# A change to a kernel

A Trainium2 kernel in raw Bass. Each change is traced through the code before it is run; then its result is given, and at the end why.

## The inputs

From the reference program:

~~~python
kernel_name = 'mk_xattn_ffn_d1_seqx_r8_f7d4ae'
~~~

The reference program's inputs, by name, type and shape:

~~~text
x: float32 [64, 128, 128]
ctx_1024: float32 [64, 120, 128]
fside_1x1xSxS2_0: float32 [1, 1, 128, 120]
L0_xattn_Wq: float32 [1024, 128]
L0_xattn_Wk: float32 [1024, 128]
L0_xattn_Wv: float32 [1024, 128]
L0_xattn_Wp: float32 [128, 1024]
L0_ffn_gate_w: float32 [8, 128]
L0_ffn_w_gate: float32 [8, 512, 128]
L0_ffn_w_up: float32 [8, 512, 128]
L0_ffn_w_down: float32 [8, 128, 512]
~~~

## The kernel

This version passes the check below. Parts that the changes do not touch are left out, as marked.

~~~python
from contextlib import ExitStack
import concourse.bass as bass
from concourse import mybir
ALU = mybir.AluOpType
ACT = mybir.ActivationFunctionType
AX = mybir.AxisListType.X
F32 = mybir.dt.float32
F16 = mybir.dt.float16
U32 = mybir.dt.uint32
EPS = 1e-5
WSCALE = 16.0
FRONT = 5
DRAIN = 4
PV_LAG = 4
TURN_LAG = PV_LAG + 1
PROJ_LAG = PV_LAG + 2
def cross_attention_moe_kernel(nc, x, ctx_t, bias, wqkv_t, wp_t, gate_t, ffn_w, out):
    S, B, D = x.shape
    K = ctx_t.shape[2]
    HD = wqkv_t.shape[1] // 3
    PAIRS = wp_t.shape[1]
    H = 2 * PAIRS
    DH = HD // H
    GROUPS = 4
    GH = H // GROUPS
    GP = PAIRS // GROUPS
    E = gate_t.shape[1]
    I = ffn_w.shape[1] // (3 * E)
    CAP = S // E * 2
    WCH = ffn_w.shape[1] // B
    SCORE = float(D) ** -0.5 / (WSCALE * WSCALE)
    assert S == 128 and D == 128 and DH == 64 and B % 16 == 0 and CAP == 32
    QK = GP * (S + K)
    OW = DH + 1
    with ExitStack() as ctx:
        def sb(name, shape, dt):
            return ctx.enter_context(nc.sbuf_tensor(name, shape, dt))
        def sem(name):
            return ctx.enter_context(nc.semaphore(name))
        x_sb = sb("x_sb", [S, B, D], F32)
# ... lines 41 to 44 left out
        logits = sb("logits", [S, B, E], F32)
        ident = sb("ident", [128, 128], F32)
        ident_h = sb("ident_h", [128, 128], F16)
        iota = sb("iota", [128, 128], F32)
        gate_sb = sb("gate_sb", [D, E], F32)
# ... lines 50 to 53 left out
def attention(nc, v):
    x, ctx_t, bias, wqkv_t, wp_t, gate_t, ffn_w = (v[n] for n in (
        "x", "ctx_t", "bias", "wqkv_t", "wp_t", "gate_t", "ffn_w"))
    S, B, D, K, HD, H, DH, E = (v[n] for n in ("S", "B", "D", "K", "HD", "H", "DH", "E"))
    PAIRS, GROUPS, GH, GP, WCH, SCORE, QK, OW = (v[n] for n in (
        "PAIRS", "GROUPS", "GH", "GP", "WCH", "SCORE", "QK", "OW"))
    x_sb, xg_hi, xg_lo, ffn_hi, ffn_lo, logits, ident, ident_h, iota, gate_sb = (v[n] for n in (
        "x_sb", "xg_hi", "xg_lo", "ffn_hi", "ffn_lo", "logits", "ident", "ident_h", "iota", "gate_sb"))
    with ExitStack() as ctx:
        def sb(name, shape, dt):
            return ctx.enter_context(nc.sbuf_tensor(name, shape, dt))
        def two(name, shape, dt):
            return [sb(f"{name}{i}", shape, dt) for i in range(2)]
        def bank(name):
            return ctx.enter_context(nc.psum_tensor(name, [128, 512], F32))
        sem = v["sem"]
        w_hi = sb("w_hi", [D, 3 * HD], F16)
        w_lo = sb("w_lo", [D, 3 * HD], F16)
        wp_sb = sb("wp_sb", [2 * DH, PAIRS, D], F32)
        bias_sb = sb("bias_sb", [S, K], F32)
        half = sb("half", [128, 2], F32)
        ctx_f = two("ctx_f", [D, K], F32)
        ctx_hi = two("ctx_hi", [D, K], F16)
        ctx_lo = two("ctx_lo", [D, K], F16)
        wst = two("wst", [D, WCH], F32)
        wsc = sb("wsc", [D, WCH], F32)
        stats = sb("stats", [S, 2, 6], F32)
        mv = sb("mv", [S, 2, 2], F32)
        vpe = sb("vpe", [S, 2], F32)
        rstd = sb("rstd", [S, 2], F32)
        xn = sb("xn", [S, D], F32)
        xn_hi = sb("xn_hi", [S, D], F16)
        xn_lo = sb("xn_lo", [S, D], F16)
# ... lines 87 to 97 stand in the diff
        p_parts = [sb(f"p_parts{i}", [S, 2, GH, 128], F16) for i in range(GROUPS)]
        pT = [sb(f"pT{i}", [128, 2 * GH, S], F16) for i in range(GROUPS)]
        rsum = sb("rsum", [S, GH], F32)
        o_sb = two("o_sb", [S, GH, DH], F32)
# ... lines 102 to 123 stand in the diff
        pT_moved = [sem(f"pT_moved{i}") for i in range(GROUPS)]
        pv_written, o_ready = sem("pv_written"), sem("o_ready")
        oT_written, oT_ready = sem("oT_written"), sem("oT_ready")
        proj_written, x1_ready = sem("proj_written"), sem("x1_ready")
        logits_written, logits_ready = sem("logits_written"), sem("logits_ready")
        first, last = -1, B + DRAIN
        loop_end = B - 1
        assert (loop_end - FRONT) % 2 == 0
        def live(b):
            return not isinstance(b, int) or 0 <= b < B
        def upto(count):
            return min(count, B) if isinstance(count, int) else count
        def some(count):
            return not isinstance(count, int) or count > 0
        def alone(eng):
            eng.nop(nofuse=True)
# ... lines 140 to 147 left out
        def behind(t, g, k):
            return t - 1 + (g - k) // GROUPS, (g - k) % GROUPS
        block = ctx.enter_context(nc.Block())
        @block.sync
        def _(sp):
            def load_x(b, par):
                if some(b):
                    sp.wait_ge(loaded_xc, 32 * b)
                    alone(sp)
                sp.dma_start(x_sb[:, b, :], x[:, b, :]).then_inc(loaded_xc, 16)
                if some(b - 1):
                    sp.wait_ge(ctx_ready, b - 1)
                    alone(sp)
                sp.dma_start(ctx_f[par][:, :], ctx_t[:, b, :]).then_inc(loaded_xc, 16)
            def load_ffn(b, par):
# ... lines 163 to 168 left out
                sp.dma_start(wst[par][:, :], src).then_inc(loaded_ffn, 16)
            def turn(t, g):
# ... lines 171 to 173 left out
                if some(n - GROUPS + 1):
                    sp.wait_ge(pv_written, n - GROUPS + 1)
# ... lines 176 to 178 left out
            def slot(t, par):
                if live(t - 1):
                    turn(t, 0)
                if live(t + 2):
                    load_x(t + 2, par)
                if live(t - 1):
                    turn(t, 1)
                if live(t + 1):
                    load_ffn(t + 1, (par + 1) % 2)
# ... lines 188 to 191 left out
            slots(sp, slot, end=B + 1, loop_end=loop_end - 2)
        @block.gpsimd
        def _(pool):
            pool.memset(ident[:, :], 0.0).then_inc(pool_chain, 1)
            pool.memset(half[:, :], -0.5).then_inc(const_ready, 1)
            pool.memset(vpe[:, :], 1.0).then_inc(const_ready, 1)
            pool.memset(mv[:, :, :], 1.0).then_inc(const_ready, 1)
            for i in range(2):
                pool.memset(v_hi[i][:, :, DH:OW], 1.0).then_inc(const_ready, 1)
            for i in range(GROUPS):
                pool.memset(p_parts[i][:, :, :, K:], 0.0).then_inc(const_ready, 1)
            pool.wait_ge(pool_chain, 1)
            pool.affine_select(out=ident[:, :], in_=ident[:, :], compare_op=ALU.not_equal, fill=1.0,
                               base=0, pattern=[[-1, 128]], channel_multiplier=1).then_inc(const_ready, 1)
            pool.iota(iota[:, :], pattern=[[1, 128]], base=0, channel_multiplier=0,
# ... lines 207 to 219 stand in the diff
                    pool.wait_ge(probs_ready, n + 1)
                    if some(t - 1):
                        pool.wait_ge(pT_moved[g], 16 * (t - 1))
                    alone(pool)
                    pool.tensor_copy(p_parts[g][:, 0, :, 0:K], probs[g % 2][:, :, :]).then_inc(p_hi_ready, 1)
            def slot(t, par):
                c = chain(t)
# ... lines 227 to 233 stand in the diff
                pool.wait_ge(pool_chain, c[0])
                if some(upto(t + 1)):
                    pool.wait_ge(xn_ready, upto(t + 1))
                if some(t - 4):
                    pool.wait_ge(xn2_ready, t - 4)
                pool.tensor_tensor(rstd[:, :], vpe[:, :], half[:, :], ALU.pow).then_inc(rstd_ready, 1)
                if live(t + 1):
                    pool.wait_ge(loaded_xc, (t + 2) * 32)
                    if some(4 * t):
                        pool.wait_ge(v_written, 4 * t)
                    alone(pool)
                    pool.tensor_copy(ctx_hi[i][:, :], ctx_f[i][:, :]).then_inc(pool_chain, 1)
                if live(t):
                    if some(t):
                        pool.wait_ge(ffnw_ready, t)
                    pool.wait_ge(loaded_ffn, (t + 1) * 16)
# ... lines 250 to 256 stand in the diff
                                       ALU.subtract).then_inc(ctx_ready, 1)
                    pool.wait_ge(xn_ready, t + 2)
                    if some(t + 1):
                        pool.wait_ge(xT_written, t + 1)
                    alone(pool)
                    pool.tensor_copy(xn_hi[:, :], xn[:, :]).then_inc(pool_chain, 1)
# ... lines 263 to 269 stand in the diff
                    pool.tensor_copy(ffn_hi[:, at], wsc[:, :]).then_inc(pool_chain, 1)
                if live(t - 4):
                    pool.wait_ge(xn2_ready, t - 3)
# ... lines 273 to 279 stand in the diff
                if live(t - 4):
                    pool.wait_ge(pool_chain, c[5])
                    pool.tensor_tensor(xg_lo[:, t - 4, :], xn2[:, :], xg_hi[:, t - 4, :],
                                       ALU.subtract).then_inc(xg_ready, 1)
            def chain(t):
                def before(lag, each):
                    return each * (t - lag) if not isinstance(t, int) else each * min(max(t - lag, 0), B)
                c = 1 + (t + 1) + before(-1, 2) + before(0, 2) + before(4, 1)
                out = [c + 1]
                for batch in (t + 1, t, t + 1, t, t - 4):
                    out.append(out[-1] + (1 if live(batch) else 0))
                return out
            slots(pool, slot)
        @block.scalar
        def _(act):
            for loaded_part, at in weight_parts:
                act.dma_start(w_f[:, at], wqkv_t[:, at]).then_inc(loaded_part, 16)
            act.dma_start(bias_sb[:, :], bias).then_inc(loaded_b, 16)
            act.dma_start(wp_sb[:, :, :], wp_t).then_inc(loaded_b, 16)
            act.dma_start(gate_sb[:, :], gate_t).then_inc(loaded_b, 16)
            for loaded_part, at in weight_parts:
                act.wait_ge(loaded_part, 16)
                nc.scalar.activation(w_hi[:, at], w_f[:, at], ACT.Copy, scale=WSCALE).then_inc(w_hi_ready, 1)
            def step(t, par, g):
                n = 4 * (t - 1) + g
                tw, gw, pw = (t, g - 1, par) if g else (t - 1, GROUPS - 1, (par + 1) % 2)
                b4, g4 = behind(t, g, PROJ_LAG)
                if live(b4):
                    act.wait_ge(oT_written, 4 * b4 + g4 + 1)
                    if some(4 * b4 + g4 - 1):
# ... lines 310 to 347 stand in the diff
                        act.wait_ge(p_lo_ready, n - 1)
                    for i in range(GH):
                        e = nc.scalar.activation(probs[g % 2][:, i, :], neg[g % 2][:, i, :], ACT.Exp,
                                                 bias=negmax[g % 2][:, i:i + 1], scale=-1.0)
                    e.then_inc(probs_ready, 1)
            slots(act, lambda t, par: [step(t, par, g) for g in range(GROUPS)])
            step(last, last % 2, 0)
# ... lines 355 to 366 stand in the diff
                    dve.wait_ge(scores_written, n + 1)
                    if some(n - 1):
                        dve.wait_ge(probs_ready, n - 1)
                    alone(dve)
                    for i in range(GH):
                        r = nc.vector.tensor_tensor_reduce(
                            out=neg[g % 2][:, i, :], in0=bk_s[i % 2][:, (i // 2) * K:(i // 2 + 1) * K],
                            in1=bias_sb[:, :], scale=-SCORE, scalar=3.0e38, op0=ALU.add, op1=ALU.min,
# ... lines 375 to 400 stand in the diff
                    for k in [k for k, b in ((0, t + 1), (1, t - 4)) if live(b)]:
                        a = nc.vector.bn_aggr(mv[:, k, :], stats[:, k, :])
                    a.then_inc(stats_ready, 1)
                b1, g1 = behind(t, g, 1)
                if live(b1):
# ... lines 406 to 446 stand in the diff
                dve.wait_ge(w_hi_ready, i + 1)
                nc.vector.scalar_tensor_tensor(out=w_lo[:, at], in0=w_f[:, at], scalar=WSCALE, in1=w_hi[:, at],
                                               op0=ALU.mult, op1=ALU.subtract).then_inc(w_ready, 1)
            dve.wait_ge(loaded_b, 48)
            nc.vector.tensor_scalar(bias_sb[:, :], bias_sb[:, :], 1.0 / SCORE, None,
                                    ALU.mult).then_inc(bias_ready, 1)
            dve.wait_ge(bias_ready, 1)
            slots(dve, slot, first=first + 1)
        @block.tensor
        def _(pe):
            pe.wait_ge(const_ready, 11)
            pe.wait_ge(ident_h_ready, 1)
            def product(out, lhs, rhs, **kw):
                (lh, ll), (rh, rl) = lhs, rhs
                nc.tensor.matmul(out, lh, rh, start=True, stop=False)
                nc.tensor.matmul(out, ll, rh, start=False, stop=False)
                return nc.tensor.matmul(out, lh, rl, start=False, stop=True)
            def step(t, par, g):
# ... lines 465 to 481 stand in the diff
                    p2 = par
                    pe.wait_ge(pT_moved[g2], 16 * (b2 + 1))
                    pe.wait_ge(v_lo_ready, 4 * b2 + g2 + 1)
                    if some(4 * b2 + g2):
                        pe.wait_ge(o_ready, 4 * b2 + g2)
                    for i in range(GH):
                        h = GH * g2 + i
                        ph, pl = pT[g2][0:K, i, :], pT[g2][0:K, GH + i, :]
                        nc.tensor.matmul(bk_o[:, i * OW:(i + 1) * OW], ph, v_hi[p2][0:K, h, :], start=True, stop=False)
# ... lines 491 to 539 stand in the diff
                                                ident[:, :])
                    m.then_inc(oT_written, 1)
                b4, g4 = behind(t, g, PROJ_LAG)
                if live(b4):
                    if isinstance(b4, int) and b4 + g4 == 0:
                        pe.wait_ge(loaded_b, 48)
                    pe.wait_ge(oT_ready, 4 * b4 + g4 + 1)
                    if g4 == 0:
                        if some(b4):
                            pe.wait_ge(x1_ready, b4)
                    for j in range(GP):
# ... lines 551 to 563 stand in the diff
                            c = base + 2 * DH * (GP * g + j)
# ... lines 565 to 570 stand in the diff
    logits, ident, pick, gain, sem = (v[n] for n in ("logits", "ident", "pick", "gain", "sem"))
    R = B // 16
    used = [0]
    def part(*shape):
        size = 1
        for n in shape:
            size *= n
        used[0] += size
        names = "abcd"[:len(shape)]
        dims = dict(zip(names, shape))
        flat = scratch[:, used[0] - size:used[0]]
        if len(shape) == 1:
            return flat
        return flat.rearrange(f"p ({' '.join(names)}) -> p {' '.join(names)}", **dims)
    top, total, share = part(B), part(B), part(B)
    shifted, weights = part(B, E), part(B, E)
    aff = part(R, 4, 4, E)
    affT = part(R, S)
    vals, idx_f, idx_g, vals_T = (part(R, CAP) for _ in range(4))
    idx = part(R, CAP).bitcast(U32)
    regroup = part(4, 4, 4, E // 4)
    exp_ready, aff_ready, aff_written, chain = (sem(n) for n in (
        "exp_ready", "aff_ready", "aff_written", "routing_chain"))
    shifted_ready, regroup_ready = sem("shifted_ready"), sem("regroup_ready")
    idx_ready, idx_written = sem("idx_ready"), sem("idx_written")
    count = [0]
    flat = lambda a: a.rearrange("p a b -> p (a b)")
    def done(dve, instruction):
        count[0] += 1
        instruction.then_inc(chain, 1)
        dve.wait_ge(chain, count[0])
    def take(dve, k, first, end):
        at, back = slice(8 * k, 8 * (k + 1)), end - first - 1
        for r in range(first, end):
            if k:
                dve.wait_ge(chain, count[0] - back)
            nc.vector.max(vals[:, r, at], affT[:, r, :]).then_inc(chain, 1)
            count[0] += 1
        for r in range(first, end):
            dve.wait_ge(chain, count[0] - back)
            nc.vector.max_index(idx[:, r, at], vals[:, r, at], affT[:, r, :]).then_inc(chain, 1)
            count[0] += 1
        for r in range(first, end):
            dve.wait_ge(chain, count[0] - back)
            nc.vector.match_replace(out=affT[:, r, :], in_to_replace=vals[:, r, at],
                                    in_values=affT[:, r, :], imm_value=-1.0).then_inc(chain, 1)
# ... lines 617 to 621 left out
    def tokens(dve, call, first, end):
        quads = slice(4 * first, 4 * end)
        dve.wait_ge(chain, count[0])
# ... lines 625 to 632 left out
    with nc.Block() as block:
# ... lines 634 to 654 left out
        def _(dve):
# ... lines 656 to 658 left out
            nc.vector.tensor_tensor(shifted, logits[:, :, :], over_experts(top), ALU.subtract).then_inc(shifted_ready, 1)
# ... lines 660 to 662 left out
            for r in range(R):
                at = slice(16 * r, 16 * (r + 1))
# ... lines 665 to 675 left out
def experts(nc, v):
    S, B, D, E, I, CAP = (v[n] for n in ("S", "B", "D", "E", "I", "CAP"))
    x_sb, xg_hi, xg_lo, ffn_hi, ffn_lo, ident_h, iota, pick, gain, out, sem = (v[n] for n in (
        "x_sb", "xg_hi", "xg_lo", "ffn_hi", "ffn_lo", "ident_h", "iota", "pick", "gain", "out", "sem"))
# ... lines 680 to 683 left out
    UP, DOWN = E * I, 2 * E * I
    with ExitStack() as ctx:
        def sb(name, shape, dt):
            return ctx.enter_context(nc.sbuf_tensor(name, shape, dt))
        def two(name, shape, dt):
            return [sb(f"{name}{i}", shape, dt) for i in range(2)]
        def bank(name, dt=F32):
            return ctx.enter_context(nc.psum_tensor(name, [128, 2048 // mybir.dt.size(dt)], dt))
# ... lines 692 to 704 left out
        bk_y, bk_c, bk_x = bank("bk_y2"), bank("bk_c"), bank("bk_x2")
# ... lines 706 to 709 left out
        gate_written, up_written, down_written = sem("gate_written"), sem("up_written"), sem("down_written")
        silu_ready, hid_f_ready = sem("silu_ready"), sem("hid_f_ready")
        hid_hi_ready, hid_lo_ready = sem("hid_hi_ready"), sem("hid_lo_ready")
        y_f_ready, y_hi_ready, y_lo_ready = sem("y_f_ready"), sem("y_hi_ready"), sem("y_lo_ready")
        hot_t_ready, hot_written, hot_ready = sem("hot_t_ready"), sem("hot_written"), sem("hot_ready")
        gather_written, x_in_ready = sem("gather_written"), sem("x_in_ready")
        back_ready, scatter_written, out_ready = sem("back_ready"), sem("scatter_written"), sem("out_ready")
        y_moved, stored = sem("y_moved"), sem("stored")
        pick_ready = sem("pick_ready")
        def some(count):
            return not isinstance(count, int) or count > 0
# ... lines 721 to 740 left out
        def _(sp):
# ... lines 742 to 750 left out
            def store(r, m):
# ... lines 752 to 754 left out
                at = bass.ds(b, 4) if not isinstance(b, int) else slice(b, b + 4)
                sp.dma_start(out[:, at, :], x_sb[:, at, :]).then_inc(stored, 16)
# ... lines 757 to 768 left out
        def _(pe):
# ... lines 770 to 790 left out
            def projections(r, e, n, ic):
# ... lines 792 to 794 left out
                par = r % 2
                for bk, written, free, base in ((bk_g, gate_written, silu_ready, 0), (bk_u, up_written, hid_f_ready, UP)):
# ... lines 797 to 800 left out
                    at = bass.ds(base + e * I + ic * 128, 128)
# ... lines 802 to 805 left out
                    nc.tensor.matmul(o, ffn_hi[:, at], lo, start=False, stop=True).then_inc(written, 1)
            def down(n, e, par):
# ... lines 808 to 810 left out
                for m in range(M):
                    for ic in range(IC):
                        at = bass.ds(DOWN + e * I + ic * D, D)
# ... lines 814 to 840 left out
            def step(r, e, odd, with_gather, with_scatter):
                n = E * r + e
                m = quad_of(e, odd)
                later = not isinstance(e, int) or e > 1
                projections(r, e, n, 0)
                if with_gather and odd:
                    gather(r + 1, m, 1)
                projections(r, e, n, 1)
                if with_gather:
                    if later and not odd:
                        scattered(r)
                    gather(r + 1, m, 2) if odd else turn(r + 1, m)
                projections(r, e, n, 2)
                if not (isinstance(n, int) and n == 0):
                    if later and not odd:
                        scattered(r)
                    down(n - 1, e - 1 if not isinstance(e, int) or e > 0 else E - 1, 1 - odd)
                if with_scatter:
                    scatter(r - 1, 0, bk_q[0])
                if with_gather:
                    gather(r + 1, m, 3 if odd else 0)
                projections(r, e, n, 3)
                if with_scatter:
                    scatter(r - 1, 1, bk_q[1])
                    pe.wait_ge(y_f_ready, n)
                    scatter(r - 1, 2, bk_q[2])
                    pe.wait_ge(hot_ready, min(4 * (r + 1), 4 * R) if isinstance(r, int) else 4 * r + 5)
                    scatter(r - 1, 3, bk_q[3])
# ... lines 869 to 884 left out
        def _(act):
# ... lines 886 to 895 left out
            def gate(n, ic):
# ... lines 897 to 900 left out
                nc.scalar.activation(silu[ic % 2][:, :], bk_g[ic % 2][:, :], ACT.Silu,
                                     scale=1.0 / WSCALE).then_inc(silu_ready, 1)
            def hid_hi(n, ic, par):
                k = IC * n + ic
                act.wait_ge(hid_f_ready, k + 1)
                nc.scalar.copy(hid[0][par][:, ic, :], hid_f[ic % 2][:, :]).then_inc(hid_hi_ready, 1)
            def y_hi(n):
# ... lines 908 to 910 left out
                nc.scalar.copy(y[:, 0, :, :].rearrange("p a b -> p (a b)"), y_f[:, :]).then_inc(y_hi_ready, 1)
            def step(r, e, odd, with_gather, with_scatter):
                n = E * r + e
                m = quad_of(e, odd)
                first = isinstance(n, int) and n == 0
                if not first:
                    hid_hi(n - 1, IC - 1, 1 - odd)
                gate(n, 0)
                if with_gather and odd:
                    x_in_part(r + 1, m, 1)
                gate(n, 1)
                hid_hi(n, 0, odd)
                if with_gather and odd:
                    x_in_part(r + 1, m, 2)
                gate(n, 2)
                hid_hi(n, 1, odd)
                hid_hi(n, 2, odd)
                if with_gather and odd:
                    x_in_part(r + 1, m, 3)
                gate(n, 3)
                if not first:
                    y_hi(n - 1)
                if with_gather and not odd:
                    x_in_part(r + 1, m, 0)
# ... lines 935 to 942 left out
        def _(pool):
            def hid_lo(n, ic, par):
                k = IC * n + ic
                pool.wait_ge(hid_hi_ready, k + 1)
                nc.gpsimd.tensor_tensor(hid[1][par][:, ic, :], hid_f[ic % 2][:, :], hid[0][par][:, ic, :],
                                        ALU.subtract).then_inc(hid_lo_ready, 1)
            def y_lo(n):
                pool.wait_ge(y_hi_ready, n + 1)
                part = [y[:, i, :, :].rearrange("p a b -> p (a b)") for i in range(2)]
                nc.gpsimd.tensor_tensor(part[1], y_f[:, :], part[0], ALU.subtract).then_inc(y_lo_ready, 1)
            def step(r, e, odd, with_gather, with_scatter):
                n = E * r + e
                first = isinstance(n, int) and n == 0
                if not first:
                    hid_lo(n - 1, IC - 1, 1 - odd)
                for ic in range(IC - 1):
                    hid_lo(n, ic, odd)
                if not first:
                    y_lo(n - 1)
# ... lines 962 to 965 left out
        def _(dve):
# ... lines 967 to 1003 left out
            def add(r, m, bk):
                a = M * r + m
                dve.wait_ge(scatter_written, a + 1)
                at = x_sb[:, bass.ds(16 * r + 4 * m, 4), :]
# ... lines 1008 to 1010 left out
            def step(r, e, odd, with_gather, with_scatter):
                n = E * r + e
                m = quad_of(e, odd)
                if with_gather and not odd:
                    hot_rows(r + 1, m)
                hidden(n, 0)
                hidden(n, 1)
                if with_gather and not odd:
                    hot_columns(r + 1, m)
                hidden(n, 2)
                if not odd and not (isinstance(n, int) and n == 0):
                    scatter_rows(M * r + m - 1)
                if not (isinstance(n, int) and n == 0):
                    if isinstance(e, int) and e == 0:
                        gated(n - 1, r - 1, E - 1)
                    else:
                        gated(n - 1, r, e - 1)
                if with_scatter:
                    add(r - 1, 0, bk_q[0])
                hidden(n, 3)
                if with_scatter:
                    for m in range(1, M):
                        add(r - 1, m, bk_q[m])
# ... lines 1034 to 1077 left out
~~~

## The check

Each version is built for the chip and then run in the instruction-level simulator with its race detector on. The run must end, and the outputs must be finite and agree with the reference within bounds. A version can fail by a data race, a semaphore race, a deadlock, NaN or inf, wrong values, a read of memory that it has not written, or a refusal by the build. The simulator fills memory that was never written with NaN and refuses most reads of bytes that still belong to an earlier tile.

## Change 1, to the kernel above

~~~diff
--- before.py
+++ after.py
@@ -87,11 +87,9 @@
         xn2 = sb("xn2", [S, D], F32)
         xT = two("xT", [D, 2, S], F16)
         x2T = sb("x2T", [D, S], F32)
-        qk_hi = two("qk_hi", [128, GROUPS, QK], F16)
-        qk_lo = two("qk_lo", [128, GROUPS, QK], F16)
+        qk = two("qk", [128, GROUPS, QK], F32)
         v_hi = two("v_hi", [128, H, OW], F16)
         v_lo = two("v_lo", [128, H, DH], F16)
-        v_f = two("v_f", [128, GH, DH], F32)
         neg = two("neg", [S, GH, K], F32)
         negmax = two("negmax", [S, GH], F32)
         probs = two("probs", [S, GH, K], F32)
@@ -102,22 +100,24 @@
         oT = two("oT", [2 * DH, GP, S], F32)
         w_f = sb("w_f", [D, 3 * HD], F32)
         bk_s = [bank("bk_s0"), bank("bk_s1")]
-        bk_a, bk_b, bk_o, bk_x, bk_y = (bank(n) for n in ("bk_a", "bk_b", "bk_o", "bk_x", "bk_y"))
+        bk_a, bk_b, bk_o, bk_x, bk_y, bk_m = (bank(n) for n in ("bk_a", "bk_b", "bk_o", "bk_x", "bk_y", "bk_m"))
+        xn_turned, x2_turned, gate_out = bk_m[:, 0:128].bitcast(F16), bk_m[:, 128:256], bk_m[:, 256:256 + E]
         loaded_wv, loaded_wq, loaded_wk = sem("loaded_wv"), sem("loaded_wq"), sem("loaded_wk")
         loaded_b, loaded_xc, loaded_ffn = sem("loaded_b"), sem("loaded_xc"), sem("loaded_ffn")
-        weight_parts = ((loaded_wv, slice(2 * HD, 3 * HD)), (loaded_wq, slice(0, HD)), (loaded_wk, slice(HD, 2 * HD)))
+        weight_parts = ((loaded_wq, slice(0, HD)), (loaded_wk, slice(HD, 2 * HD)), (loaded_wv, slice(2 * HD, 3 * HD)))
         const_ready = sem("const_ready")
         ident_h_ready = sem("ident_h_ready")
         w_hi_ready, w_ready = sem("w_hi_ready"), sem("w_ready")
         bias_ready = sem("bias_ready")
         ctx_ready, ffnw_ready = sem("ctx_ready"), sem("ffnw_ready")
-        pool_chain, dve_chain = sem("pool_chain"), sem("dve_chain")
+        pool_chain = sem("pool_chain")
+        x_stats_ready, x1_stats_ready, rsum_ready = sem("x_stats_ready"), sem("x1_stats_ready"), sem("rsum_ready")
         stats_ready, rstd_ready = sem("stats_ready"), sem("rstd_ready")
         xn_ready, xn2_ready = sem("xn_ready"), sem("xn2_ready")
         xg_ready = sem("xg_ready")
         xT_written, x2T_written = sem("xT_written"), sem("x2T_written")
         xn_parts_ready, xT_ready, x2T_ready = sem("xn_parts_ready"), sem("xT_ready"), sem("x2T_ready")
-        qk_written, qk_hi_ready, qk_lo_ready = sem("qk_written"), sem("qk_hi_ready"), sem("qk_lo_ready")
+        qk_written, qk_ready = sem("qk_written"), sem("qk_ready")
         v_written, v_hi_ready, v_lo_ready = sem("v_written"), sem("v_hi_ready"), sem("v_lo_ready")
         scores_written, neg_ready, probs_ready = sem("scores_written"), sem("neg_ready"), sem("probs_ready")
         p_hi_ready, p_lo_ready = sem("p_hi_ready"), sem("p_lo_ready")
@@ -207,13 +207,6 @@
                       allow_small_or_imprecise_dtypes=True).then_inc(const_ready, 1)
             pool.wait_ge(const_ready, 11)
             pool.tensor_copy(ident_h[:, :], ident[:, :]).then_inc(ident_h_ready, 1)
-            def values(t, g, par):
-                if live(t):
-                    pool.wait_ge(v_hi_ready, 4 * t + g + 1)
-                    if some(4 * (t - 2) + g + 1):
-                        pool.wait_ge(pv_written, 4 * (t - 2) + g + 1)
-                    pool.tensor_tensor(v_lo[par][0:K, GH * g:GH * (g + 1), :], v_f[g % 2][0:K, :, :],
-                                       v_hi[par][0:K, GH * g:GH * (g + 1), 0:DH], ALU.subtract).then_inc(v_lo_ready, 1)
             def upper_parts(t, g):
                 if live(t - 1):
                     n = 4 * (t - 1) + g
@@ -227,7 +220,6 @@
                 at = slice(t * WCH, (t + 1) * WCH) if isinstance(t, int) else bass.ds(t * WCH, WCH)
                 i = (par + 1) % 2
                 upper_parts(t - 1, GROUPS - 1)
-                values(t - 1, GROUPS - 1, i)
                 pool.wait_ge(stats_ready, t + 2)
                 alone(pool)
                 pool.tensor_scalar(vpe[:, :], mv[:, :, 1], EPS, None, ALU.add).then_inc(pool_chain, 1)
@@ -250,7 +242,6 @@
                     alone(pool)
                     pool.tensor_scalar(wsc[:, :], wst[par][:, :], WSCALE, None, ALU.mult).then_inc(pool_chain, 1)
                 upper_parts(t, 0)
-                values(t, 0, par)
                 if live(t + 1):
                     pool.wait_ge(pool_chain, c[1])
                     pool.tensor_tensor(ctx_lo[i][:, :], ctx_f[i][:, :], ctx_hi[i][:, :],
@@ -263,7 +254,6 @@
                     pool.wait_ge(pool_chain, c[3])
                     pool.tensor_tensor(xn_lo[:, :], xn[:, :], xn_hi[:, :], ALU.subtract).then_inc(xn_parts_ready, 1)
                 upper_parts(t, 1)
-                values(t, 1, par)
                 if live(t):
                     pool.wait_ge(pool_chain, c[2])
                     alone(pool)
@@ -273,7 +263,6 @@
                     alone(pool)
                     pool.tensor_copy(xg_hi[:, t - 4, :], xn2[:, :]).then_inc(pool_chain, 1)
                 upper_parts(t, 2)
-                values(t, 2, par)
                 if live(t):
                     pool.wait_ge(pool_chain, c[4])
                     pool.tensor_tensor(ffn_lo[:, at], wsc[:, :], ffn_hi[:, at], ALU.subtract).then_inc(ffnw_ready, 1)
@@ -310,38 +299,32 @@
                         act.wait_ge(proj_written, 4 * b4 + g4 - 1)
                     nc.scalar.copy(oT[g4 % 2][:, :, :].rearrange("p a b -> p (a b)"),
                                    bk_x[:, 0:GP * S]).then_inc(oT_ready, 1)
-                if gw == 2 and live(tw - 4):
-                    act.wait_ge(x2T_written, tw - 3)
-                    if live(b4):
-                        act.wait_ge(oT_written, 4 * b4 + g4 + 1)
-                    if some(tw - 4):
-                        act.wait_ge(logits_written, tw - 4)
-                    nc.scalar.copy(x2T[:, :], bk_x[:, 384:512]).then_inc(x2T_ready, 1)
                 if live(tw):
                     act.wait_ge(qk_written, 4 * tw + gw + 1)
                     if some(4 * (tw - 2) + gw + 1):
                         act.wait_ge(scores_written, 4 * (tw - 2) + gw + 1)
-                    nc.scalar.copy(qk_hi[pw][:, gw, :], bk_a[:, 0:QK]).then_inc(qk_hi_ready, 1)
+                    nc.scalar.copy(qk[pw][:, gw, :], bk_a[:, 0:QK]).then_inc(qk_ready, 1)
+                    act.wait_ge(v_written, 4 * tw + gw + 1)
+                    if some(4 * (tw - 2) + gw + 1):
+                        act.wait_ge(pv_written, 4 * (tw - 2) + gw + 1)
+                    nc.scalar.copy(v_hi[pw][0:K, GH * gw:GH * (gw + 1), 0:DH],
+                                   bk_b[0:K, 0:GH * DH].rearrange("p (a b) -> p a b", a=GH)).then_inc(v_hi_ready, 1)
+                if gw == 2:
+                    if live(tw - 4):
+                        act.wait_ge(x2T_written, tw - 3)
+                    if live(tw + 1):
+                        act.wait_ge(xT_written, tw + 2)
+                        if some(4 * tw):
+                            act.wait_ge(qk_written, 4 * tw)
+                        nc.scalar.copy(xT[(pw + 1) % 2][:, :, :].rearrange("p a b -> p (a b)"),
+                                       xn_turned).then_inc(xT_ready, 1)
+                    if live(tw - 4):
+                        if some(tw - 4):
+                            act.wait_ge(logits_written, tw - 4)
+                        nc.scalar.copy(x2T[:, :], x2_turned).then_inc(x2T_ready, 1)
                 if gw == GROUPS - 1 and live(tw - 4):
                     act.wait_ge(logits_written, tw - 3)
-                    if live(tw):
-                        act.wait_ge(v_written, 4 * tw + gw + 1)
-                    nc.scalar.copy(logits[:, tw - 4, :], bk_b[:, 256:256 + E]).then_inc(logits_ready, 1)
-                if live(tw):
-                    act.wait_ge(v_written, 4 * tw + gw + 1)
-                    if some(4 * tw + gw - 1):
-                        act.wait_ge(v_lo_ready, 4 * tw + gw - 1)
-                    values = bk_b[0:K, 0:GH * DH].rearrange("p (a b) -> p a b", a=GH)
-                    nc.scalar.copy(v_f[gw % 2][0:K, :, :], values)
-                    if some(4 * (tw - 2) + gw + 1):
-                        act.wait_ge(pv_written, 4 * (tw - 2) + gw + 1)
-                    nc.scalar.copy(v_hi[pw][0:K, GH * gw:GH * (gw + 1), 0:DH], values).then_inc(v_hi_ready, 1)
-                if gw == 2 and live(tw + 1):
-                    act.wait_ge(xT_written, tw + 2)
-                    if some(4 * tw):
-                        act.wait_ge(qk_written, 4 * tw)
-                    nc.scalar.copy(xT[(pw + 1) % 2][:, :, :].rearrange("p a b -> p (a b)"),
-                                   bk_x[:, 256:384].bitcast(F16)).then_inc(xT_ready, 1)
+                    nc.scalar.copy(logits[:, tw - 4, :], gate_out).then_inc(logits_ready, 1)
                 if live(t - 1):
                     act.wait_ge(neg_ready, n + 1)
                     if some(n - 1):
@@ -355,12 +338,7 @@
         @block.vector
         def _(dve):
             dve.wait_ge(const_ready, 11)
-            def chain(t):
-                if not isinstance(t, int):
-                    return (t + 1) + (t - 3) + 4 * (t - 1) - PV_LAG
-                part = lambda lag: min(max(t - lag, 0), B)
-                return part(-1) + part(3) + max(min(4 * (t - 1) - PV_LAG, 4 * B), 0)
-            def step(t, par, g, c):
+            def step(t, par, g):
                 n = 4 * (t - 1) + g
                 tw, gw, pw = (t, g - 1, par) if g else (t - 1, GROUPS - 1, (par + 1) % 2)
                 if live(t - 1):
@@ -375,26 +353,52 @@
                             accum_out=negmax[g % 2][:, i:i + 1])
                     r.then_inc(neg_ready, 1)
                 if live(tw):
-                    dve.wait_ge(qk_hi_ready, 4 * tw + gw + 1)
-                    if some(4 * (tw - 2) + gw + 1):
-                        dve.wait_ge(scores_written, 4 * (tw - 2) + gw + 1)
-                    nc.vector.tensor_tensor(qk_lo[pw][:, gw, :], bk_a[:, 0:QK], qk_hi[pw][:, gw, :],
-                                            ALU.subtract).then_inc(qk_lo_ready, 1)
-                if g == 0 and live(t + 1):
-                    dve.wait_ge(loaded_xc, (t + 2) * 32)
-                    alone(dve)
-                    nc.vector.bn_stats(stats[:, 0, :], x_sb[:, t + 1, :]).then_inc(dve_chain, 1)
-                    c = c + 1
-                stats_count = c
+                    dve.wait_ge(v_hi_ready, 4 * tw + gw + 1)
+                    at = slice(GH * gw, GH * (gw + 1))
+                    nc.vector.tensor_tensor(v_lo[pw][0:K, at, :], bk_b[0:K, 0:GH * DH].rearrange("p (a b) -> p a b", a=GH),
+                                            v_hi[pw][0:K, at, 0:DH], ALU.subtract).then_inc(v_lo_ready, 1)
                 b2, g2 = behind(t, g, PV_LAG)
                 if live(b2):
                     dve.wait_ge(pv_written, 4 * b2 + g2 + 1)
+                    if some(4 * b2 + g2):
+                        dve.wait_ge(o_ready, 4 * b2 + g2)
                     o = bk_o[:, 0:GH * OW].rearrange("p (a b) -> p a b", a=GH)
-                    nc.vector.reciprocal(rsum[:, :], o[:, :, DH]).then_inc(dve_chain, 1)
-                    c = c + 1
+                    nc.vector.reciprocal(rsum[:, :], o[:, :, DH]).then_inc(rsum_ready, 1)
+                if g == (PROJ_LAG + 3) % GROUPS and live(t - 3):
+                    dve.wait_ge(proj_written, 4 * (t - 3) + 4)
+                    nc.vector.tensor_tensor(x_sb[:, t - 3, :], x_sb[:, t - 3, :], bk_y[:, 0:D],
+                                            ALU.add).then_inc(x1_ready, 1)
+                if g == 0 and live(t + 1):
+                    dve.wait_ge(loaded_xc, (t + 2) * 32)
+                    if some(t + 1):
+                        dve.wait_ge(stats_ready, t + 1)
+                    alone(dve)
+                    nc.vector.bn_stats(stats[:, 0, :], x_sb[:, t + 1, :]).then_inc(x_stats_ready, 1)
+                if live(b2):
+                    dve.wait_ge(rsum_ready, 4 * b2 + g2 + 1)
+                    if some(4 * b2 + g2 - 1):
+                        dve.wait_ge(oT_written, 4 * b2 + g2 - 1)
+                    nc.vector.scalar_tensor_tensor(
+                        out=o_sb[g2 % 2][:, :, :], in0=o[:, :, 0:DH], scalar=1.0 / WSCALE,
+                        in1=rsum[:, :].rearrange("p (a b) -> p a b", b=1).to_broadcast([S, GH, DH]),
+                        op0=ALU.mult, op1=ALU.mult).then_inc(o_ready, 1)
+                if g == (PROJ_LAG + 3) % GROUPS and live(t - 3):
+                    dve.wait_ge(x1_ready, t - 2)
+                    alone(dve)
+                    nc.vector.bn_stats(stats[:, 1, :], x_sb[:, t - 3, :]).then_inc(x1_stats_ready, 1)
+                if g == 1 and live(t + 1):
+                    dve.wait_ge(rstd_ready, t + 2)
+                    if some(t + 1):
+                        dve.wait_ge(xn_parts_ready, t + 1)
+                    nc.vector.tensor_scalar(xn[:, :], x_sb[:, t + 1, :], mv[:, 0, 0:1], rstd[:, 0:1],
+                                            ALU.subtract, ALU.mult).then_inc(xn_ready, 1)
                 if g == 0:
-                    if some(stats_count):
-                        dve.wait_ge(dve_chain, stats_count)
+                    if live(t + 1):
+                        dve.wait_ge(x_stats_ready, t + 2)
+                    if live(t - 4):
+                        dve.wait_ge(x1_stats_ready, t - 3)
+                        if some(t - 4):
+                            dve.wait_ge(xn2_ready, t - 4)
                     if some(t + 1):
                         dve.wait_ge(rstd_ready, t + 1)
                     alone(dve)
@@ -406,41 +410,17 @@
                     dve.wait_ge(p_hi_ready, 4 * b1 + g1 + 1)
                     nc.vector.tensor_tensor(p_parts[g1][:, 1, :, 0:K], probs[g1 % 2][:, :, :],
                                             p_parts[g1][:, 0, :, 0:K], ALU.subtract).then_inc(p_lo_ready, 1)
-                if live(b2):
-                    dve.wait_ge(dve_chain, c)
-                    if some(4 * b2 + g2 - 1):
-                        dve.wait_ge(oT_written, 4 * b2 + g2 - 1)
-                    nc.vector.scalar_tensor_tensor(
-                        out=o_sb[g2 % 2][:, :, :], in0=o[:, :, 0:DH], scalar=1.0 / WSCALE,
-                        in1=rsum[:, :].rearrange("p (a b) -> p a b", b=1).to_broadcast([S, GH, DH]),
-                        op0=ALU.mult, op1=ALU.mult).then_inc(o_ready, 1)
-                if g == 1:
+                if g == 1 and live(t - 4):
                     dve.wait_ge(rstd_ready, t + 2)
-                    if live(t + 1):
-                        if some(t + 1):
-                            dve.wait_ge(xn_parts_ready, t + 1)
-                        nc.vector.tensor_scalar(xn[:, :], x_sb[:, t + 1, :], mv[:, 0, 0:1], rstd[:, 0:1],
-                                                ALU.subtract, ALU.mult).then_inc(xn_ready, 1)
-                    if live(t - 4):
-                        if some(t - 4):
-                            dve.wait_ge(x2T_written, t - 4)
-                        if some(t - 4):
-                            dve.wait_ge(xg_ready, t - 4)
-                        nc.vector.tensor_scalar(xn2[:, :], x_sb[:, t - 4, :], mv[:, 1, 0:1], rstd[:, 1:2],
-                                                ALU.subtract, ALU.mult).then_inc(xn2_ready, 1)
-                if g == (PROJ_LAG + 3) % GROUPS and live(t - 3):
-                    dve.wait_ge(proj_written, 4 * (t - 3) + 4)
-                    nc.vector.tensor_tensor(x_sb[:, t - 3, :], x_sb[:, t - 3, :], bk_y[:, 0:D],
-                                            ALU.add).then_inc(x1_ready, 1)
-                    dve.wait_ge(x1_ready, t - 2)
-                    alone(dve)
-                    nc.vector.bn_stats(stats[:, 1, :], x_sb[:, t - 3, :]).then_inc(dve_chain, 1)
-                    c = c + 1
-                return c
+                    if some(t - 4):
+                        dve.wait_ge(x2T_written, t - 4)
+                    if some(t - 4):
+                        dve.wait_ge(xg_ready, t - 4)
+                    nc.vector.tensor_scalar(xn2[:, :], x_sb[:, t - 4, :], mv[:, 1, 0:1], rstd[:, 1:2],
+                                            ALU.subtract, ALU.mult).then_inc(xn2_ready, 1)
             def slot(t, par):
-                c = chain(t)
                 for g in range(GROUPS):
-                    c = step(t, par, g, c)
+                    step(t, par, g)
             slot(first, first % 2)
             for i in range(3):
                 at = weight_parts[i][1]
@@ -465,17 +445,15 @@
                 n = 4 * (t - 1) + g
                 if live(t - 1):
                     p1 = (par + 1) % 2
-                    pe.wait_ge(qk_lo_ready, n + 1)
+                    pe.wait_ge(qk_ready, n + 1)
                     if some(n):
                         pe.wait_ge(neg_ready, n)
                     for j in range(GP):
-                        for lo_q, lo_k in ((0, 0), (1, 0), (0, 1)):
-                            for h in range(2):
-                                r = slice(DH * h, DH * (h + 1))
-                                q = (qk_hi, qk_lo)[lo_q][p1][r, g, j * S:(j + 1) * S]
-                                k = (qk_hi, qk_lo)[lo_k][p1][r, g, GP * S + j * K:GP * S + (j + 1) * K]
-                                m = nc.tensor.matmul(bk_s[h][:, j * K:(j + 1) * K], q, k,
-                                                     start=lo_q + lo_k == 0, stop=lo_k == 1)
+                        for h in range(2):
+                            r = slice(DH * h, DH * (h + 1))
+                            m = nc.tensor.matmul(bk_s[h][:, j * K:(j + 1) * K], qk[p1][r, g, j * S:(j + 1) * S],
+                                                 qk[p1][r, g, GP * S + j * K:GP * S + (j + 1) * K],
+                                                 start=True, stop=True)
                     m.then_inc(scores_written, 1)
                 b2, g2 = behind(t, g, PV_LAG)
                 if live(b2):
@@ -491,49 +469,11 @@
                         nc.tensor.matmul(bk_o[:, i * OW:i * OW + DH], ph, v_lo[p2][0:K, h, :], start=False, stop=False)
                         m = nc.tensor.matmul(bk_o[:, i * OW:(i + 1) * OW], pl, v_hi[p2][0:K, h, :], start=False, stop=True)
                     m.then_inc(pv_written, 1)
-                if g == 0:
-                    if some(upto(t - 4)):
-                        pe.wait_ge(logits_ready, upto(t - 4))
-                if live(t):
-                    if some(4 * t + g):
-                        pe.wait_ge(v_hi_ready, 4 * t + g)
-                if g == GROUPS - 1 and live(t - 4):
-                    pe.wait_ge(x2T_ready, t - 3)
-                    nc.tensor.matmul(bk_b[:, 256:256 + E], x2T[:, :], gate_sb[:, :],
-                                     start=True, stop=True).then_inc(logits_written, 1)
-                if live(t):
-                    if g == 0:
-                        if isinstance(t, int) and t == 0:
-                            pe.wait_ge(w_ready, 1)
-                        pe.wait_ge(ctx_ready, t + 1)
-                    cT = ctx_hi[par][:, :], ctx_lo[par][:, :]
-                    c = 2 * HD + GH * DH * g
-                    product(bk_b[0:K, 0:GH * DH], cT, (w_hi[:, c:c + GH * DH], w_lo[:, c:c + GH * DH])
-                            ).then_inc(v_written, 1)
                 b3, g3 = behind(t, g, TURN_LAG)
-                if live(b3) or g == 2:
-                    if live(b3) and some(4 * b3 + g3):
-                        pe.wait_ge(oT_ready, 4 * b3 + g3)
-                    if g == 3:
-                        if live(t + 1) and some(t + 2):
-                            pe.wait_ge(xT_ready, t + 2)
-                        if live(t - 4) and some(t - 3):
-                            pe.wait_ge(x2T_ready, t - 3)
-                    if g == 2:
-                        if live(t) and some(t + 1):
-                            pe.wait_ge(xT_ready, t + 1)
-                        if live(t - 4) and some(t - 4):
-                            pe.wait_ge(x2T_ready, t - 4)
-                        if live(t + 1):
-                            pe.wait_ge(xn_parts_ready, t + 2)
-                            parts = bk_x[:, 256:384].bitcast(F16)
-                            nc.tensor.transpose(parts[:, 0:S], xn_hi[:, :], ident_h[:, :])
-                            nc.tensor.transpose(parts[:, S:2 * S], xn_lo[:, :], ident_h[:, :]).then_inc(xT_written, 1)
-                        if live(t - 4):
-                            pe.wait_ge(xn2_ready, t - 3)
-                            nc.tensor.transpose(bk_x[:, 384:512], xn2[:, :], ident[:, :]).then_inc(x2T_written, 1)
                 if live(b3):
                     pe.wait_ge(o_ready, 4 * b3 + g3 + 1)
+                    if some(4 * b3 + g3):
+                        pe.wait_ge(oT_ready, 4 * b3 + g3)
                     for j in range(GP):
                         m = nc.tensor.transpose(bk_x[:, j * S:(j + 1) * S],
                                                 o_sb[g3 % 2][:, 2 * j:2 * j + 2, :].rearrange("p a b -> p (a b)"),
@@ -551,13 +491,15 @@
                         m = nc.tensor.matmul(bk_y[:, 0:D], oT[g4 % 2][:, j, :], wp_sb[:, GP * g4 + j, :],
                                              start=(g4 == 0 and j == 0), stop=(g4 == GROUPS - 1 and j == GP - 1))
                     m.then_inc(proj_written, 1)
+                cT = ctx_hi[par][:, :], ctx_lo[par][:, :]
                 if live(t):
                     if g == 0:
                         if isinstance(t, int) and t == 0:
-                            pe.wait_ge(w_ready, 3)
+                            pe.wait_ge(w_ready, 2)
                         pe.wait_ge(xT_ready, t + 1)
+                        pe.wait_ge(ctx_ready, t + 1)
                     if some(4 * t + g):
-                        pe.wait_ge(qk_lo_ready, 4 * t + g)
+                        pe.wait_ge(qk_ready, 4 * t + g)
                     xp = xT[par][:, 0, :], xT[par][:, 1, :]
                     for j in range(GP):
                         for base, at, wide, r in ((0, j * S, S, xp), (HD, GP * S + j * K, K, cT)):
@@ -565,6 +507,34 @@
                             w = w_hi[:, c:c + 2 * DH], w_lo[:, c:c + 2 * DH]
                             m = product(bk_a[:, at:at + wide], w, r)
                     m.then_inc(qk_written, 1)
+                if g == 2:
+                    if some(upto(t - 4)):
+                        pe.wait_ge(logits_ready, upto(t - 4))
+                    if live(t) and some(t + 1):
+                        pe.wait_ge(xT_ready, t + 1)
+                    if live(t - 4):
+                        if some(t - 4):
+                            pe.wait_ge(x2T_ready, t - 4)
+                        pe.wait_ge(xn2_ready, t - 3)
+                        nc.tensor.transpose(x2_turned, xn2[:, :], ident[:, :]).then_inc(x2T_written, 1)
+                    if live(t + 1):
+                        pe.wait_ge(xn_parts_ready, t + 2)
+                        nc.tensor.transpose(xn_turned[:, 0:S], xn_hi[:, :], ident_h[:, :])
+                        nc.tensor.transpose(xn_turned[:, S:2 * S], xn_lo[:, :], ident_h[:, :]).then_inc(xT_written, 1)
+                if g == GROUPS - 1 and live(t - 4):
+                    pe.wait_ge(x2T_ready, t - 3)
+                    if live(t + 1):
+                        pe.wait_ge(xT_ready, t + 2)
+                    nc.tensor.matmul(gate_out, x2T[:, :], gate_sb[:, :],
+                                     start=True, stop=True).then_inc(logits_written, 1)
+                if live(t):
+                    if isinstance(t, int) and t == 0 and g == 0:
+                        pe.wait_ge(w_ready, 3)
+                    if some(4 * t + g):
+                        pe.wait_ge(v_lo_ready, 4 * t + g)
+                    c = 2 * HD + GH * DH * g
+                    product(bk_b[0:K, 0:GH * DH], cT, (w_hi[:, c:c + GH * DH], w_lo[:, c:c + GH * DH])
+                            ).then_inc(v_written, 1)
             slots(pe, lambda t, par: [step(t, par, g) for g in range(GROUPS)])
 def routing(nc, v, scratch, bk_aff, bk_idx):
     S, B, E, CAP = (v[n] for n in ("S", "B", "E", "CAP"))
~~~

### Trace

1. The hunks, in order.
- Buffers: `qk_hi`/`qk_lo` (F16) become `qk` (F32), and `v_f` goes.
- PSUM: new bank `bk_m` with views `xn_turned`, `x2_turned`, `gate_out`. `weight_parts` becomes wq, wk, wv.
- Semaphores: `dve_chain`, `qk_hi_ready` and `qk_lo_ready` go. `x_stats_ready`, `x1_stats_ready`, `rsum_ready` and `qk_ready` come.
- Pool: `values` (the `v_lo` subtraction) removed, with its `v_hi_ready` and `pv_written` waits.
- Scalar: one `qk` copy, direct `v_hi` copy, and `xT`, `x2T`, `logits` read from `bk_m`.
- Vector: counter `c` removed, `v_lo` added, steps reordered.
- Tensor: F32 scores, v product moved to the step's end, turns and gate moved to `bk_m`, w_ready waits 2 and 3.

2. Space. Two F32 `qk` buffers take the bytes of four F16 ones, and `v_f` is released. PSUM has bk_s0, bk_s1, a, b, o, x, y, m: 8 banks of 2 KiB, 16 KiB of 16 KiB. The attention banks sit in their own ExitStack. The printed top level shows no bank; lines 41 to 44 and 50 to 53 are left out. With CAP = 32 and S = 128, E is 8, so `gate_out` is columns 256:264, disjoint from 0:128 and 128:256. The semaphore count rises by one.

3. Weights. ACT and DVE both walk `weight_parts` in order, so `w_ready` 1, 2, 3 mean wq, wk, wv. At t=0, g=0 the q/k products wait for 2 and the v product for 3. Each column range is ready before its read.

4. Scores. `qk[p1][r, g, ...]` is F32 for both operands, 64 rows starting at 0 or 64, one matmul with start and stop. Heads h=0 and h=1 are different row tiles but write `bk_s[0]` and `bk_s[1]`, separate banks. Precision rises over the F16 split. The Trainium skill (TensorE) has fp32 operands loaded by the matmul's own path, and nothing in it forbids a 64-row tile at partition 64. `qk` is written after `scores_written` 4(tw-2)+gw+1; PE reads after `qk_ready` n+1. Rewriting `bk_a` waits for `qk_ready` 4t+g, and only ACT reads that bank now. Closed.

5. `bk_b`. PE's v product increments `v_written`; ACT copies to `v_hi`, then DVE waits `v_hi_ready` and subtracts, then PE waits `v_lo_ready` 4t+g. For t=0, g=1 that is 1: both readers have finished. Is `v_lo[pw]` safe without its own `pv_written` wait? ACT waits `pv_written` 4(tw-2)+gw+1 before `v_hi`, and DVE waits on ACT, so the order is inherited. The PV matmuls keep `v_lo_ready` 4*b2+g2+1. The operand pair is one PSUM and one SBUF input, legal on VectorE. The ones column `DH:OW` is untouched.

6. Pool after removal. `chain(t)` counts only `pool_chain` increments: two for t+1, two for t, one for t-4, plus vpe. `values` incremented `v_lo_ready`, so no constant shifts. Pool's `ctx_hi` waits `v_written` 4t; the v product now follows q/k in the same PE step, and matmuls complete in order, so this also covers the k product's reads of ctx.

7. `bk_m`, where several parties share a bank.
- t=-1, g=2: waits `xn_parts_ready` 1, turns xn. ACT at (-1, 3) waits `xT_written` 1 and copies to xT[0], which slot 0 reads.
- t=4, g=2: PE waits `xT_ready` 5 and `xn2_ready` 1, turns x2, then `xn_parts_ready` 6, turns xn. ACT waits `x2T_written` 1 and `xT_written` 6 before either copy, so it does not read while the second turn writes.
- t=4, g=3: the gate matmul waits `x2T_ready` 1 and `xT_ready` 6, so both reads are over. ACT reads `gate_out` after `logits_written` 1.
- t=5, g=2: PE waits `logits_ready` 1 before touching the bank.
- t=B+3: waits `logits_ready` B-1 and `x2T_ready` B-1; no xn. The final `step(last, ..., 0)` reads the last gate result.
No group accumulates in this bank, so cleared bits do not matter. F16 turns have even, contiguous runs.

8. DVE counters. `x_stats_ready` after batch t+1 is t+2, which the aggregate awaits; `x1_stats_ready` for batch t-4 is t-3, made in slot t-1 at g=1. `rsum_ready` 4*b2+g2+1 matches one reciprocal per step. `x1_ready` is t-2 after batch t-3. All four agree.

9. A moved wait: `bn_stats(stats[:, 1, :])` at g=1 formerly came after `rstd_ready` t+2, which covered the g=0 `bn_aggr` read of the same bytes. It now precedes that wait. Is the overwrite ordered? It waits `x1_ready` t-2, the completion of an add issued after the aggregate on the same queue. The Trainium skill (TensorE and PSUM) calls the VectorE queue strict FIFO. This alone speaks of queue order, so the code matters too: `a.then_inc(stats_ready, 1)` sits only on the last of two aggregates and `r.then_inc(neg_ready, 1)` only on the last reduction, yet readers rely on all of them. Completion of the later add therefore covers the aggregate.

10. Other reuse on DVE. `rsum` is rewritten after `o_ready` 4*b2+g2. `mv` is rewritten after `rstd_ready` t+1 (Pool's read) and, for column 1, `xn2_ready` t-4; the xn read of column 0 precedes an awaited `x_stats_ready` instruction. `xn` is rewritten after `xn_parts_ready` t+1 and `xn2` after `x2T_written` and `xg_ready` t-4. The aggregate always has a live k: t+1 up to B-2, t-4 from 4 on, with B at least 16.

11. Cycles. At (t,1) DVE waits `proj_written` 4(t-3)+4 before its o result. PE (t,1) reaches the projection needing `o_ready` of the previous step and ACT's oT copy, first in ACT (t,1); neither needs DVE's o of (t,1). PE (t,2) needs xn parts: DVE (t,1) xn, then Pool after `upper_parts(t, 0)`, which needs ACT (t,0). xn2 follows p_lo, whose `p_hi_ready` comes from that same earlier `upper_parts(t, 0)`. PE (t,3) gate needs ACT (t,3), which needs only PE (t,2). PE's v at (t,3) needs DVE (t,3)'s `v_lo` of (t,2), which needs ACT (t,3) too. Every edge runs backward; no ring appears. `bk_x` now holds only oT, guarded by `oT_ready` 4*b3+g3.

12. Weighing: no fault was found. The riskiest accesses are the shared `bk_m`, closed by the gate's `pe.wait_ge(xT_ready, t + 2)` and the double wait in ACT, and the moved `bn_stats`, closed by `dve.wait_ge(x1_ready, t - 2)`. What remains is the unseen top level beside eight full banks. The forecast is a pass.

Verdict before the run: it passes the check (chance of passing: 80 in 100).

### Result

The version passed the check. It also gave the right result on a Trainium2 chip.

## Why change 1 passed

A near version failed with a data race:

~~~text
RaceCondition: Single-core race (core 0)
WRITE(mv) without proper synchronization with prior op READ(mv) which is DVE instruction #3522, but this WRITE is only synchronized with DVE instructions through #3521.
Prior Instruction I-2436 : DVE TensorScalarPtr wait:S[xg_ready]>=62 out=[dt.float32@xn2_set:[[128, 128], [1, 128]]] in=[dt.float32@x_sb_set+7936:[[8192, 128], [1, 128]], dt.float32@mv_set+2:[[4, 128], [1, 1]], dt.float32@rstd_set+1:[[2, 128], [1, 1]]] op0=AluOpType.subtract reverse0=False op1=AluOpType.mult reverse1=False apply_transpose=False is_tensor_scalar_addr=False is_scalar_tensor_tensor=False is_tensor_tensor_scan=False negate_second_output=False  update:S[xn2_ready]++1
[cut]
~~~

From that version to this one:

~~~diff
--- before.py
+++ after.py
@@ -398,4 +398,6 @@
                     if live(t - 4):
                         dve.wait_ge(x1_stats_ready, t - 3)
+                        if some(t - 4):
+                            dve.wait_ge(xn2_ready, t - 4)
                     if some(t + 1):
                         dve.wait_ge(rstd_ready, t + 1)
~~~

The tightest place is `bn_aggr(mv[:, k, :], ...)` with k=1. It overwrites the `mv` column that the previous slot's `xn2` instruction reads. The line that orders the two is `dve.wait_ge(xn2_ready, t - 4)`.

In the kernel before the change, `xn2` came before the batch t-3 add and `bn_stats` in the g=1 step. The next slot's wait on `dve_chain` for that `bn_stats` therefore covered the `xn2` read as well. The change puts `xn2` last in g=1, after `bn_stats`, so `x1_stats_ready` no longer covers it.

The near version's message fits the last slots. The row of 8192 elements gives B = 64. Offset 7936 is batch 62, so the read is at t=66, and the next `mv` write is likely the one at t=67, g=0. After `xn2` at t=66 no live reciprocal follows, because b2 is 64, so no `rsum_ready` wait covers it. `rstd_ready` 68 comes from Pool's slot 66, where the only `xn2_ready` wait ahead of that increment is for 62; the wait for 63 comes after it. The write is thus synchronized only through #3521, one short of #3522.

With the added line, t=67 waits for 63, the increment made by that very instruction. The rule comes from the message: same-queue order alone does not count as synchronization for this overwrite.

The trace in hindsight. The forecast was right, and step 10 decided it: "for column 1, `xn2_ready` t-4" is the line that the near version lacks. The step gave it half a sentence and did not work the tail, where it is needed; step 12 ranked `bk_m` and the moved `bn_stats` first instead.

Step 4 has a false attribution: "The Trainium skill (TensorE) has fp32 operands loaded by the matmul's own path". That page says a separate LDWEIGHTS loads the stationary operand, and that fast weight load excludes FP32.

The pass settles the doubt about eight banks beside the left-out top level, on which step 2 rested. Step 7's last trips rest on the left-out `slots` body.

To carry over. When a reordering moves a reader behind the instruction whose completion used to cover it, check the next overwrite in the last slots too, where other covering instructions are no longer live.
